# Attention loop: the engine that evacuates the probs-times-values bank, and the schedule of the first value matmuls of a head

A Trainium2 kernel in raw Bass, reviewed for correctness before it was run.

## The reference

~~~python
import numpy as np
import jax
import jax.numpy as jnp
def _softmax(x, axis=-1):
    return jax.nn.softmax(x, axis=axis)
def _gelu(x):
    return jax.nn.gelu(x, approximate=True)
def _silu(x):
    return jax.nn.silu(x)
def _sigmoid(x):
    return jax.nn.sigmoid(x)
def _layernorm(x, axis=-1, eps=1e-05):
    m = jnp.mean(x, axis=axis, keepdims=True)
    v = jnp.var(x, axis=axis, keepdims=True)
    return (x - m) / jnp.sqrt(v + eps)
def _scatter_add(tgt, idx, src, axis=0):
    return tgt.at[idx].add(src)
def _segment_sum(src, seg, n):
    return jax.ops.segment_sum(src, seg, n)
kernel_name = 'mk_vit_tower_d1_tok_img256_r4_03af98'
def setup_inputs(seed: int=0):
    np.random.seed(seed)
    _w = jnp.asarray
    def _rec_inputs():
        import jax
        import jax.numpy as jnp
        _rk = jax.random.key(seed)
        x = 7.22013e-05 + 1.00017 * jax.random.normal(jax.random.fold_in(_rk, 1), (4, 1, 1024, 64), jnp.float32)
        return x
    x = _rec_inputs()
    def _L0_tok_setup():
        import jax, jax.numpy as jnp
        import numpy as np
        T, D_IN, D_INT, D_OUT, B = (1024, 64, 64, 64, 8)
        key = jax.random.key(seed)
        ks = jax.random.split(key, 12)
        s_in = 1.0 / np.sqrt(D_IN)
        s_int = 1.0 / np.sqrt(D_INT)
        return {'x_batched': jax.random.normal(ks[0], (B, 1, T, D_IN), dtype=jnp.float32), 'd_gamma_batched': jax.random.uniform(ks[1], (T, T), dtype=jnp.float32), 'Wq': jax.random.uniform(ks[2], (D_IN, D_INT), jnp.float32, -s_in, s_in), 'bq': jax.random.uniform(ks[3], (D_INT,), jnp.float32, -s_in, s_in), 'Wk': jax.random.uniform(ks[4], (D_IN, D_INT), jnp.float32, -s_in, s_in), 'bk': jax.random.uniform(ks[5], (D_INT,), jnp.float32, -s_in, s_in), 'Wv': jax.random.uniform(ks[6], (D_IN, D_INT), jnp.float32, -s_in, s_in), 'bv': jax.random.uniform(ks[7], (D_INT,), jnp.float32, -s_in, s_in), 'Wo': jax.random.uniform(ks[8], (D_INT, D_OUT), jnp.float32, -s_int, s_int), 'bo': jax.random.uniform(ks[9], (D_OUT,), jnp.float32, -s_int, s_int), 'prelu_a': jnp.float32(0.25)}
    _L0_tok_all = _L0_tok_setup()
    _L0_tok_in = {k: v for k, v in _L0_tok_all.items() if k in ('d_gamma_batched', 'Wq', 'bq', 'Wk', 'bk', 'Wv', 'bv', 'Wo', 'bo', 'prelu_a')}
    del _L0_tok_all
    def _L0_attn_setup():
        import jax, jax.numpy as jnp
        import numpy as np
        B, N, C, H = (1024, 64, 64, 8)
        key = jax.random.key(seed)
        ks = jax.random.split(key, 6)
        return {'x': jax.random.normal(ks[0], (B, N, C), dtype=jnp.float32), 'qkv_w': jax.random.normal(ks[1], (C, 3 * C), dtype=jnp.float32) * 0.02, 'qkv_b': jax.random.normal(ks[2], (3 * C,), dtype=jnp.float32) * 0.02, 'proj_w': jax.random.normal(ks[3], (C, C), dtype=jnp.float32) * 0.02, 'proj_b': jax.random.normal(ks[4], (C,), dtype=jnp.float32) * 0.02, 'rpb_table': jax.random.normal(ks[5], (2 * N - 1, H), dtype=jnp.float32) * 0.02}
    _L0_attn_all = _L0_attn_setup()
    _L0_attn_in = {k: v for k, v in _L0_attn_all.items() if k in ('qkv_w', 'qkv_b', 'proj_w', 'proj_b', 'rpb_table')}
    del _L0_attn_all
    def _L0_ffn_setup():
        import jax, jax.numpy as jnp
        import numpy as np
        E = 8
        K = 2
        D = 64
        H = 128
        DOUT = 64
        EPS = 1e-05
        key = jax.random.key(seed)
        ks = jax.random.split(key, 9)
        s = 0.02
        return {'x': jax.random.normal(ks[0], (4, 2048, D), jnp.float32), 'gamma': 1.0 + 0.05 * jax.random.normal(ks[1], (D,), jnp.float32), 'beta': 0.05 * jax.random.normal(ks[2], (D,), jnp.float32), 'Wr': 0.01 * jax.random.normal(ks[3], (D, E), jnp.float32), 'br': jnp.zeros((E,), jnp.float32), 'W1': s * jax.random.normal(ks[4], (E, D, H), jnp.float32), 'b1': s * jax.random.normal(ks[5], (E, H), jnp.float32), 'W2': s * jax.random.normal(ks[6], (E, H, DOUT), jnp.float32), 'b2': s * jax.random.normal(ks[7], (E, DOUT), jnp.float32)}
    _L0_ffn_all = _L0_ffn_setup()
    _L0_ffn_in = {k: v for k, v in _L0_ffn_all.items() if k in ('gamma', 'beta', 'Wr', 'br', 'W1', 'b1', 'W2', 'b2')}
    del _L0_ffn_all
    return {'x': x, 'L0_tok_d_gamma_batched': _L0_tok_in['d_gamma_batched'], 'L0_tok_Wq': _L0_tok_in['Wq'], 'L0_tok_bq': _L0_tok_in['bq'], 'L0_tok_Wk': _L0_tok_in['Wk'], 'L0_tok_bk': _L0_tok_in['bk'], 'L0_tok_Wv': _L0_tok_in['Wv'], 'L0_tok_bv': _L0_tok_in['bv'], 'L0_tok_Wo': _L0_tok_in['Wo'], 'L0_tok_bo': _L0_tok_in['bo'], 'L0_tok_prelu_a': _L0_tok_in['prelu_a'], 'L0_attn_qkv_w': _L0_attn_in['qkv_w'], 'L0_attn_qkv_b': _L0_attn_in['qkv_b'], 'L0_attn_proj_w': _L0_attn_in['proj_w'], 'L0_attn_proj_b': _L0_attn_in['proj_b'], 'L0_attn_rpb_table': _L0_attn_in['rpb_table'], 'L0_ffn_gamma': _L0_ffn_in['gamma'], 'L0_ffn_beta': _L0_ffn_in['beta'], 'L0_ffn_Wr': _L0_ffn_in['Wr'], 'L0_ffn_br': _L0_ffn_in['br'], 'L0_ffn_W1': _L0_ffn_in['W1'], 'L0_ffn_b1': _L0_ffn_in['b1'], 'L0_ffn_W2': _L0_ffn_in['W2'], 'L0_ffn_b2': _L0_ffn_in['b2']}
def reference(x, L0_tok_d_gamma_batched, L0_tok_Wq, L0_tok_bq, L0_tok_Wk, L0_tok_bk, L0_tok_Wv, L0_tok_bv, L0_tok_Wo, L0_tok_bo, L0_tok_prelu_a, L0_attn_qkv_w, L0_attn_qkv_b, L0_attn_proj_w, L0_attn_proj_b, L0_attn_rpb_table, L0_ffn_gamma, L0_ffn_beta, L0_ffn_Wr, L0_ffn_br, L0_ffn_W1, L0_ffn_b1, L0_ffn_W2, L0_ffn_b2):
    import jax
    import jax.numpy as jnp
    def _L0_tok_ref(x_batched, d_gamma_batched, Wq, bq, Wk, bk, Wv, bv, Wo, bo, prelu_a):
        import jax, jax.numpy as jnp
        import numpy as np
        T, D_IN, D_INT, D_OUT, B = (1024, 64, 64, 64, 8)
        x = x_batched.reshape(x_batched.shape[0], T, D_IN)
        q = x @ Wq + bq
        k = x @ Wk + bk
        v = x @ Wv + bv
        scores = jnp.einsum('btd,bsd->bts', q, k)
        retained = jnp.einsum('bts,bsd->btd', d_gamma_batched * scores, v)
        y = retained @ Wo + bo
        out = jnp.where(y >= 0, y, prelu_a * y)
        return out
    def _L0_attn_ref(x, qkv_w, qkv_b, proj_w, proj_b, rpb_table):
        import jax, jax.numpy as jnp
        import numpy as np
        B, N, C, H = (1024, 64, 64, 8)
        Bw, Nw, Cd = x.shape
        nh = rpb_table.shape[1]
        dh = Cd // nh
        scale = dh ** (-0.5)
        qkv = (x @ qkv_w + qkv_b).reshape(Bw, Nw, 3, nh, dh)
        q, k, v = (qkv[:, :, 0], qkv[:, :, 1], qkv[:, :, 2])
        attn = jnp.einsum('bnhd,bmhd->bhnm', q * scale, k)
        coords = jnp.arange(Nw)
        rel_idx = coords[:, None] - coords[None, :] + (Nw - 1)
        bias = jnp.transpose(rpb_table[rel_idx], (2, 0, 1))
        attn = jax.nn.softmax(attn + bias[None], axis=-1)
        out = jnp.einsum('bhnm,bmhd->bnhd', attn, v).reshape(Bw, Nw, Cd)
        return out @ proj_w + proj_b
    def _L0_ffn_ref(x, gamma, beta, Wr, br, W1, b1, W2, b2):
        import jax, jax.numpy as jnp
        import numpy as np
        E = 8
        K = 2
        D = 64
        H = 128
        DOUT = 64
        EPS = 1e-05
        mu = jnp.mean(x, axis=-1, keepdims=True)
        var = jnp.mean(jnp.square(x - mu), axis=-1, keepdims=True)
        xn = (x - mu) * jax.lax.rsqrt(var + EPS) * gamma + beta
        logits = jnp.einsum('bsd,de->bse', xn, Wr) + br
        top_vals, top_idx = jax.lax.top_k(logits, K)
        w = jax.nn.softmax(top_vals, axis=-1)
        w_full = jnp.einsum('bsk,bske->bse', w, jax.nn.one_hot(top_idx, E, dtype=w.dtype))
        y = jnp.zeros(x.shape[:-1] + (DOUT,), x.dtype)
        for e in range(E):
            h = jax.nn.gelu(jnp.einsum('bsd,dh->bsh', xn, W1[e]) + b1[e], approximate=False)
            y_e = jnp.einsum('bsh,hd->bsd', h, W2[e]) + b2[e]
            y = y + y_e * w_full[..., e, None]
        return y
    h = _L0_tok_ref(x, L0_tok_d_gamma_batched, L0_tok_Wq, L0_tok_bq, L0_tok_Wk, L0_tok_bk, L0_tok_Wv, L0_tok_bv, L0_tok_Wo, L0_tok_bo, L0_tok_prelu_a)
    h = h + _L0_attn_ref(_layernorm(h, axis=-1), L0_attn_qkv_w, L0_attn_qkv_b, L0_attn_proj_w, L0_attn_proj_b, L0_attn_rpb_table)
    h = h + _L0_ffn_ref(_layernorm(h, axis=-1), L0_ffn_gamma, L0_ffn_beta, L0_ffn_Wr, L0_ffn_br, L0_ffn_W1, L0_ffn_b1, L0_ffn_W2, L0_ffn_b2)
    return h
_drawn_inputs = setup_inputs
def setup_inputs(seed=0):
    import zlib
    import numpy as np
    out = dict(_drawn_inputs(seed))
    spreads = {'L0_ffn_br': (0.0, 0.8)}
    factors = {'L0_tok_bo': 34.095,
     'L0_attn_qkv_w': 25.08,
     'L0_attn_qkv_b': 64.0,
     'L0_attn_proj_w': 23.877,
     'L0_attn_proj_b': 64.0,
     'L0_attn_rpb_table': 200.0,
     'L0_ffn_gamma': 8.0,
     'L0_ffn_beta': 21.542,
     'L0_ffn_Wr': 8.0,
     'L0_ffn_W1': 8.0,
     'L0_ffn_b1': 64.0,
     'L0_ffn_W2': 8.0,
     'L0_ffn_b2': 64.0}
    for name, (base, spread) in spreads.items():
        noise = np.random.default_rng([zlib.crc32(name.encode()), seed]).standard_normal(out[name].shape)
        drawn = base * np.exp(spread * noise) if base else spread * noise
        out[name] = jnp.asarray(drawn.astype(out[name].dtype))
    for name, factor in factors.items():
        out[name] = (out[name] * factor).astype(out[name].dtype)
    return out
~~~

## The kernel before

This version passed the check below.

Parts that the change does not touch are left out, as marked.

~~~python
import math
import numpy as np
import concourse.bass as bass
from concourse import mybir
from contextlib import ExitStack
def vit_tower_kernel(nc, x_t, gamma_t, tok_pack, aug_pack, up_pack, wide_pack, b2_rows, rpb_rev, out):
    fp32 = mybir.dt.float32
    bf16 = mybir.dt.bfloat16
    ALU = mybir.AluOpType
    ACT = mybir.ActivationFunctionType
    AX = mybir.AxisListType.X
    P = 128
    D, N_ALL = x_t.shape
    T = gamma_t.shape[0]
    B = N_ALL // T
    NT = T // P
    HALF = T // 2
    NH, RPB = rpb_rev.shape
    DH = D // NH
    G = B * NH
    PARTS = 3
    E = b2_rows.shape[0] // PARTS
    HID = wide_pack.shape[0]
    TERMS = 6
    ROWS = TERMS * DH
    UPPER = P // 2
    MAXROWS = ROWS + PARTS
    RING = 4
    VC = 32
    FW = 2 * P
    CH = 512
    NCH = N_ALL // CH
    WARM = (5, 2, 2)
    EPS = 1e-5
    SCALE = float(DH) ** -0.5
    LOWEST = -3.0e38
    UNITS = B * E
    TILES = (slice(0, (B - 1) * NT), slice((B - 1) * NT, B * NT))
    ds = bass.ds
    qk_scratch = nc.dram_tensor("qk_parts", [2, G, DH, TERMS, T], bf16).ap()
    v_scratch = nc.dram_tensor("v_padded", [G, P, NT * VC], fp32).ap()
    o_scratch = nc.dram_tensor("outputs", [G, VC, T], fp32).ap()
    r_scratch = nc.dram_tensor("inverse_sums", [G, T], fp32).ap()
    m_scratch = nc.dram_tensor("maxima", [2, P * VC], bf16).ap()
    f_scratch = nc.dram_tensor("bias_parts", [G, PARTS, FW], bf16).ap()
    out_v = out.rearrange("(n p) d -> p n d", p=P)
    ctx = ExitStack()
    with ctx:
        def sb(name, shape, dt):
            return ctx.enter_context(nc.sbuf_tensor(name, shape, dt))
        def sem(name):
            return ctx.enter_context(nc.semaphore(name))
# ... lines 53 to 55 left out
        A = D + 1
# ... lines 57 to 66 left out
        UPS = E * HID
# ... lines 68 to 124 left out
        SQ = VC
        max_p = sb("max_p", [P, 2, SQ], bf16)
        max_t = sb("max_t", [P, 2, SQ], bf16)
        o_t = sb("o_t", [P, 2, 2 * P], fp32)
        sums = sb("sums", [P, B, D], fp32)
        inverse = sb("inverse", [P, B, D], fp32)
# ... lines 131 to 156 left out
        ps = ctx.enter_context(nc.psum_tensor("ps", [P, 8, 512], fp32))
# ... lines 158 to 220 left out
        exp_done = [sem(f"exp_done{i}") for i in range(2)]
        pv_done = [sem(f"pv_done{i}") for i in range(4)]
        o_copied = [sem(f"o_copied{u}") for u in range(RING)]
        o_stored = [sem(f"o_stored{i}") for i in range(2)]
        sums_loaded = [sem(f"sums_loaded{i}") for i in range(2)]
        sums_inverted = sem("sums_inverted")
# ... lines 227 to 260 left out
        N_OPERANDS = 5
        N_MAX_ROWS = 16
        S1A, S2A, PVB = 0, 4, 7
        def key_bank(s, j):
            return S2A + (2 if j else s % 2)
        Q_TERMS = (slice(0, 3), slice(3, 6, 2), slice(4, 5))
        K_TERMS = (slice(2, 5), slice(0, 6, 5), slice(1, 2))
# ... lines 268 to 275 left out
        def _(sp):
# ... lines 277 to 297 left out
            sp.dma_start(up_w[:, 0:UPS + E], up_pack).then_inc(up_loaded, 16)
            for counter in (*exp_done, *pv_done, *o_copied, *max_turned, *o_stored):
                sp.sem_inc(counter, 1)
            sp.wait_ge(f_ready, 1)
# ... lines 302 to 327 left out
            def store_output(copied, par, g, u):
                sp.wait_ge(o_copied[u], copied)
                sp.dma_start(o_scratch[ds(g, 1), :, :].rearrange("o x (j q) -> o j x q", j=4), o_t[:, par, :]
                             ).then_inc(o_stored[par], 16)
            def load_sums(b):
                sp.dma_start(sums[:, b, :], o_scratch[NH * b:NH * (b + 1), DH, :].rearrange("h (r q) -> h r q", q=D)
# ... lines 334 to 377 left out
            sp.wait_ge(v_stored, 16 * B)
            def attend_sp(it, first, last):
                for u in range(RING):
                    loads = not (first and u == 0) and not (last and u > 0)
                    if last and u == 0:
                        for i in range(2):
                            sp.wait_ge(o_stored[i], 16 * (G - NH) // 2 + 1)
                        for b in range(B - 1):
                            load_sums(b)
# ... lines 387 to 392 left out
                    def outputs_and_values():
                        if not (first and u == 0):
                            store_output(it + (2 if u else 1), (u - 1) % 2, it * RING + (u - 1), (u - 1) % RING)
                        if loads:
# ... lines 397 to 409 left out
            for i in range(2):
                sp.wait_ge(o_stored[i], 16 * G // 2 + 1)
            load_sums(B - 1)
            store_inverse(B - 1)
            load_inverse(B - 1)
            for b in range(B):
                halves = 2 if b == B - 1 else 1
                rows = NT // halves
                for i in range(halves):
                    sp.wait_ge(out_ready, b + 1 + i)
                    cols = slice(NT // 2 // halves * i, NT // 2 // halves * (i + 1))
                    for j in range(2):
                        first = NT * b + NT // 2 * j
                        sp.dma_start(out_v[:, first + cols.start:first + cols.stop, :],
                                     out_s[b % 2][:, NT // 2 * j + cols.start:NT // 2 * j + cols.stop, :]
                                     ).then_inc(out_stored[b % 2], 16)
# ... lines 426 to 522 left out
        def _(act):
            A = nc.scalar
# ... lines 525 to 533 left out
                    act.wait_ge(tok_scored, (b - 1) * NT)
                A.activation(k_t[:, b % 2, :], flat(5, 7), ACT.Identity, bias=bk_c).then_inc(k_copied, 1)
            def leave_q(b):
                act.wait_ge(q_projected, b + 1)
                if b >= 2:
                    act.wait_ge(tok_scored, (b - 1) * NT)
                A.activation(q_t[:, b % 2, :], ps[:, 7, :], ACT.Identity, bias=bq_c).then_inc(q_copied, 1)
            def leave_ret(n):
                act.wait_ge(tok_summed, (n + 1) * NT)
                act.wait_ge(y_turned, n)
                A.activation(ret_t[:, :], ps[:, 4, :], ACT.Copy).then_inc(ret_copied, 1)
            def leave_hn(n):
                act.wait_ge(hn_turned, n + 1)
                act.wait_ge(vv_done, n)
                A.activation(hn_t[:, :], ps[:, turn_bank(n), :], ACT.Copy).then_inc(hn_t_copied, 1)
            def high_part(n):
                act.wait_ge(qk_done, n + 1)
                act.wait_ge(bias_copied, 2)
                act.wait_ge(qk_stored[0], n * 2 * 16)
                A.activation(qk_h[:, :], flat(5, 7), ACT.Identity, bias=qk_bias[:, 0:1]).then_inc(qk_h_ready, 1)
            def middle_part(n):
                act.wait_ge(qk_r_ready, n + 1)
                act.wait_ge(qk_stored[1], n * 2 * 16)
                A.activation(qk_m[:, :], qk_rest[:, :], ACT.Copy).then_inc(qk_m_ready, 1)
            def leave_vv(n):
                act.wait_ge(vv_done, n + 1)
                act.wait_ge(v_stored, n * 16)
                for j in range(2):
                    last = A.activation(
                        v_pad[:, :, NT // 2 * j:NT // 2 * (j + 1), 0:DH].rearrange("p h m c -> p m h c"),
                        ps[:, 5 + j, 0:HALF // 2].rearrange("p (m h c) -> p m h c", h=NH, c=DH), ACT.Copy)
                last.then_inc(v_pad_ready, 1)
            act.wait_ge(folded, 1)
            A.activation(w_fold[:, :], ps[:, 3, 0:P + 3 * D], ACT.Copy).then_inc(folded_copied, 1)
            leave_k(0)
            leave_q(0)
            for b in range(B):
                if b >= 1:
                    leave_ret(b - 1)
                if b >= 2:
                    leave_hn(b - 2)
                    high_part(b - 2)
                    middle_part(b - 2)
                    leave_vv(b - 2)
                if b + 1 < B:
                    leave_k(b + 1)
                    leave_q(b + 1)
                if b == 0:
                    act.wait_ge(bias_turned, 1)
                    act.wait_ge(tables_ready, 1)
                    A.activation(qk_bias[:, :], ps[:, 7, 0:1], ACT.Identity, scale=qk_scale[:, 0:1]).then_inc(bias_copied, 1)
                    A.activation(av_b[:, :], ps[0:D, 7, P:2 * P], ACT.Copy).then_inc(bias_copied, 1)
                    act.wait_ge(bias_spread, 1)
                    A.activation(proj_bb[:, :], ps[:, 7, 2 * P:2 * P + D], ACT.Copy).then_inc(bias_kept, 1)
                if b >= 1:
                    square(b - 1)
            leave_ret(B - 1)
            leave_hn(B - 2)
            high_part(B - 2)
            square(B - 1)
            middle_part(B - 2)
            leave_vv(B - 2)
            leave_hn(B - 1)
            high_part(B - 1)
            middle_part(B - 1)
            leave_vv(B - 1)
            def output_copy(it, g, u):
                v = (u - 1) % RING
                act.wait_ge(pv_done[3], g * (NT // 4) + 1)
                act.wait_ge(o_stored[v % 2], it * 32 + 16 * (-1, 0, 0, 1)[u] + 1)
                A.activation(o_t[:, v % 2, :], ps[:, PVB, 0:2 * P], ACT.Copy).then_inc(o_copied[v], 1)
            def attend_act(it, first, last):
                for u in range(RING):
                    g = it * RING + u
                    for s in range(NT):
                        for j in range(2):
                            act.wait_ge(s2_ready, g * (2 * NT) + (2 * s + j + 1))
                            if j == 0:
                                act.wait_ge(pv_done[s % 4], g * (NT // 4) + (s // 4 + 1))
                            A.activation(probs[:, s % 4, HALF * j:HALF * (j + 1)], ps[:, key_bank(s, j), :],
                                         ACT.Exp).then_inc(exp_done[j], 1)
                        if s == 1 and not (first and u == 0):
                            output_copy(it, g, u)
            attend_act(0, True, False)
            with act.Fori(1, G // RING - 1) as it:
                attend_act(it, False, False)
            attend_act(G // RING - 1, False, True)
            output_copy(G // RING, G, 0)
            act.wait_ge(gap_ready, 1)
            A.activation(e_gap[:, TILES[0]], gap[:, TILES[0]], ACT.Exp).then_inc(e_gap_ready, 1)
            def gelu(k):
                act.wait_ge(up_done, k + 1)
                if k >= 2:
                    act.wait_ge(hid_scaled, k - 1)
                bank, e = up_bank(k), k % E
                A.activation(hid[:, k % 2, :], ps[:, bank:bank + 2, :].rearrange("p a n -> p (a n)"),
                             ACT.Gelu, bias=b1_s[:, e:e + 1]).then_inc(gelu_done, 1)
            def leave_ye(b):
                act.wait_ge(down_done, E * (b + 1))
                act.wait_ge(ffn_done, b)
                if b < B - 1:
                    A.activation(ye_t, ps[:, 6, :], ACT.Copy).then_inc(ye_copied, 1)
                    return
                for i in range(2):
                    cols = slice(HALF // 2 * i, HALF // 2 * (i + 1))
                    A.activation(ye_t[:, cols], ps[:, 6, cols], ACT.Copy).then_inc(ye_copied, 1)
            def norm_copy(b):
                act.wait_ge(xn_turned, b + 1)
                A.activation(xf[:, b, :], ps[:, 7, :], ACT.Identity, scale=gam_c, bias=bet_c).then_inc(xf_ready, 1)
            def logits_copy(b):
                act.wait_ge(routed, b + 1)
                act.wait_ge(lg_turned, 2)
                A.activation(lg_t[0:UPPER, 0, :], ps[0:UPPER, 7, :], ACT.Copy).then_inc(lg_t_copied, 1)
            def weights_copy(b):
                act.wait_ge(w_turned, 2)
                A.activation(wt[:, b, :], ps[:, 7, :].bitcast(bf16)[:, 0:HALF], ACT.Copy).then_inc(w_t_copied, 1)
            WITHIN = {E + 1: (leave_ye, 0), E + 3: (norm_copy, B - 1), E + 5: (logits_copy, B - 1),
                      2 * E + 1: (leave_ye, 1), 2 * E + 4: (weights_copy, B - 1), 3 * E + 1: (leave_ye, 2)}
            act.wait_ge(pv_done[0], G * (NT // 4) + 1)
            for k in range(UNITS):
                if k == 1:
                    act.wait_ge(pv_done[1], G * (NT // 4) + 1)
                gelu(k)
                if k in WITHIN:
                    stage, b = WITHIN[k]
                    stage(b)
            leave_ye(B - 1)
        @block.vector
        def _(dve):
            V = nc.vector
            def chain(counter, base):
                count = [0]
                def step(ins):
                    count[0] += 1
                    ins.then_inc(counter, 1)
                    dve.wait_ge(counter, base + count[0])
                return step
            V.memset(sq[:, :, :], 0.0).then_inc(warm_ready, 1)
            dve.wait_ge(tok_w_loaded, 2 * 16)
            V.tensor_copy(bv_b[:, :], bv_c[0:D, :].to_broadcast([D, P])).then_inc(bv_spread, 1)
            V.memset(half_pow[:, :], -0.5)
            V.memset(zeros[:, :], 0.0)
            V.memset(qk_scale[0:D, :], SCALE)
            V.memset(qk_scale[D:P, :], 1.0).then_inc(tables_ready, 1)
            for e in range(E):
                V.memset(rank[:, :, e:e + 1], float(E - e))
            def small_tables():
                dve.wait_ge(aug_loaded, 3 * 16)
                V.tensor_scalar(qkv_w[:, 0:D], qkv_w[:, 0:D], SCALE, None, ALU.mult).then_inc(qk_scaled, 1)
                dve.wait_ge(small_loaded, 3 * 16)
                dve.wait_ge(pads_ready, 1)
                step = chain(dve_seq, 0)
                step(V.tensor_scalar(f_diff[:, P:P + RPB], rpb_s[:, :], rpb_s[:, 0:1], None, ALU.subtract))
                step(V.tensor_copy(f_p[:, 0, :], f_diff[:, :]))
# ... lines 688 to 726 left out
            def turn_maxima(n, par, sent):
                dve.wait_ge(max_split, n + 1)
                if sent is not None:
                    for j in range(2):
                        dve.wait_ge(max_rows[sent[0]][j], sent[1])
# ... lines 732 to 769 left out
                dve.wait_ge(qk_h_ready, n + 1)
                dve.wait_ge(qk_l_ready, n)
                V.scalar_tensor_tensor(out=qk_rest[:, :], in0=ps[:, 5:7, :].rearrange("p a n -> p (a n)"),
                                       scalar=qk_bias[:, 0:1], in1=qk_h[:, :], op0=ALU.add,
                                       op1=ALU.subtract).then_inc(qk_r_ready, 1)
            def low_part(n):
                dve.wait_ge(qk_r_ready, n + 1)
                dve.wait_ge(qk_m_ready, n + 1)
                dve.wait_ge(qk_stored[2], n * 2 * 16)
                V.tensor_tensor(qk_l[:, :], qk_rest[:, :], qk_m[:, :], ALU.subtract).then_inc(qk_l_ready, 1)
            leave_v(0)
            for b in range(B):
                for s in range(NT):
                    gate(b, s)
                    if b == 0 and s == 5:
                        small_tables()
                    if b >= 2 and s == 2:
                        rest_part(b - 2)
                    if b >= 2 and s == 3:
                        low_part(b - 2)
                    if b >= 1 and s == 4:
                        activate(b - 1)
                    if b >= 1 and s == 5:
                        first_center(b - 1)
                    if b >= 1 and s == 6:
                        norm_var(b - 1)
                    if b + 1 < B and s == NT - 1:
                        leave_v(b + 1)
                    if b >= 1 and s == NT - 1:
                        norm_scale(b - 1)
            def first_maxima(a, z):
                for i in range(a, z):
                    row_max(i // NT, i % NT, i // NT)
            first_maxima(0, 2)
            activate(B - 1)
            first_center(B - 1)
            rest_part(B - 2)
            norm_var(B - 1)
            norm_scale(B - 1)
            first_maxima(2, 3)
            low_part(B - 2)
            first_maxima(3, 4)
            rest_part(B - 1)
            first_maxima(4, 8)
            turn_maxima(0, 0, None)
            low_part(B - 1)
            first_maxima(8, 2 * NT)
            def invert_sums(b):
                dve.wait_ge(sums_loaded[b // (B - 1)], 16 * (1 if b == B - 1 else B - 1))
                V.reciprocal(inverse[:, b, :], sums[:, b, :]).then_inc(sums_inverted, 1)
            def add_residual(b):
                h_b = h_all[:, NT * b:NT * (b + 1), :]
                dve.wait_ge(proj_done, b + 1)
                dve.wait_ge(h_biased, b + 1)
                V.tensor_tensor(h_b, h_b, ps[:, proj_bank(b), :].rearrange("p (m d) -> p m d", d=D),
                                ALU.add).then_inc(res_seq, 1)
            def center(b):
                dve.wait_ge(res_seq, b + 1)
                norm_center(h_all[:, NT * b:NT * (b + 1), :], B + b)
            def variance(b):
                norm_var(B + b)
            def scale(b):
                norm_scale(B + b)
            def norm_affine(b):
                dve.wait_ge(xn_turned, b + 1)
                V.tensor_scalar(xf[:, b, :], ps[:, 1, :], gam_c, bet_c, ALU.mult, ALU.add).then_inc(xf_ready, 1)
            def attend_dve(it, first, last):
                for u in range(RING):
                    g = it * RING + u
                    for s in range(NT):
                        if not (last and u >= RING - 2):
                            if s == 0:
                                dve.wait_ge(max_split, g + 1)
                            row_max(g + 2, s, u % 2)
                        if s == 0 and not (last and u == RING - 1):
                            turn_maxima(g + 1, (u + 1) % 2, None if first and u == 0 else
                                        ((u + 1) % 2, it * (2 * N_MAX_ROWS) + (u + 1) // 2 * N_MAX_ROWS))
                        if last and (u, s) == (0, 5):
                            for b in range(B - 1):
                                invert_sums(b)
            attend_dve(0, True, False)
            with dve.Fori(1, G // RING - 1) as it:
                attend_dve(it, False, False)
            attend_dve(G // RING - 1, False, True)
            for stage, b in ((add_residual, 0), (center, 0), (add_residual, 1), (center, 1), (variance, 0),
                             (add_residual, 2), (scale, 0), (variance, 1), (norm_affine, 0), (center, 2),
                             (scale, 1), (variance, 2), (norm_affine, 1), (scale, 2), (norm_affine, 2)):
                stage(b)
            step = chain(route_seq, 0)
            def tiles(m, h):
                return m[:, TILES[h]]
            def tiles_e(m, h):
                return m[:, TILES[h], :]
            def over_e(m, h):
                return tiles(m, h).rearrange("p (m o) -> p m o", o=1).to_broadcast([P, TILES[h].stop - TILES[h].start, E])
            def first_of(logits, top, hot, h):
                step(V.tensor_reduce(tiles(top, h), tiles_e(logits, h), AX, ALU.max))
                step(V.tensor_tensor(tiles_e(eq, h), tiles_e(logits, h), over_e(top, h), ALU.is_equal))
                step(V.tensor_tensor(tiles_e(eq, h), tiles_e(eq, h), tiles_e(rank, h), ALU.mult))
                step(V.tensor_reduce(tiles(rk, h), tiles_e(eq, h), AX, ALU.max))
                step(V.tensor_tensor(tiles_e(hot, h), tiles_e(rank, h), over_e(rk, h), ALU.is_equal))
            def logits_copy(k):
                rows = slice(0, UPPER) if k else slice(0, P)
                dve.wait_ge(routed, 2 + k)
                V.tensor_copy(lg_t[rows, k, :], ps[rows, k, :]).then_inc(lg_t_copied, 1)
            def logits_bias(b, of, t):
                lg_v = of.rearrange("p (c t x) -> p c t x", t=t, x=VC)[:, :, :, 0:E]
                br_v = br_b.rearrange("p (c t e) -> p c t e", c=1, t=1).to_broadcast([P, NT // 2, t, E])
                V.tensor_tensor(lg[:, NT * b:NT * b + t * NT // 2, :].rearrange("p (t c) e -> p c t e", t=t), lg_v, br_v,
                                ALU.add).then_inc(lg_read, 1)
            def route_first(h):
                dve.wait_ge(lg_turned, 2 + h)
                if h:
                    logits_bias(B - 1, ps[:, 7, 0:HALF // 2], 2)
                else:
                    logits_bias(0, ps[:, 0, :], 4)
                    logits_bias(2, ps[:, 1, 0:HALF // 2], 2)
                dve.wait_ge(lg_read, 2 + h)
                first_of(lg, top1, hot1, h)
            def route_second(h):
                step(V.scalar_tensor_tensor(out=tiles_e(lg2, h), in0=tiles_e(hot1, h), scalar=LOWEST,
                                            in1=tiles_e(lg, h), op0=ALU.mult, op1=ALU.add))
                first_of(lg2, top2, hot2, h)
                V.tensor_tensor(tiles(gap, h), tiles(top2, h), tiles(top1, h), ALU.subtract).then_inc(gap_ready, 1)
            def route_weights(h):
                dve.wait_ge(e_gap_ready, h + 1)
                step(V.tensor_scalar(tiles(den, h), tiles(e_gap, h), 1.0, None, ALU.add))
                step(V.reciprocal(tiles(w_top1, h), tiles(den, h)))
                step(V.tensor_tensor(tiles(w_top2, h), tiles(w_top1, h), tiles(e_gap, h), ALU.mult))
                step(V.tensor_tensor(tiles_e(hot1, h), tiles_e(hot1, h), over_e(w_top1, h), ALU.mult))
                step(V.tensor_tensor(tiles_e(hot2, h), tiles_e(hot2, h), over_e(w_top2, h), ALU.mult))
                step(V.tensor_tensor(tiles_e(w_full, h), tiles_e(hot1, h), tiles_e(hot2, h), ALU.add))
            def route_parts(h):
                batches = slice(0, B - 1) if h == 0 else slice(B - 1, B)
                n = batches.stop - batches.start
                for j in range(2):
                    p0, p1, p2 = (w_p[:, batches, :, j, E * i:E * (i + 1)] for i in range(PARTS))
                    full, rest = (tiles_e(m, h).rearrange("p (b j c) e -> p b j c e", b=n, j=2)[:, :, j]
                                  for m in (w_full, w_rest))
                    step(V.tensor_copy(p0, full))
                    step(V.tensor_tensor(rest, full, p0, ALU.subtract))
                    step(V.tensor_copy(p1, rest))
                    last = V.tensor_tensor(p2, rest, p1, ALU.subtract)
                    if j == 0:
                        step(last)
                last.then_inc(w_split, 1)
            def weights_copy():
                dve.wait_ge(w_turned, 1)
                V.tensor_copy(wt[:, 0:B - 1, :].rearrange("p b n -> p (b n)"),
                              ps[:, 0:2, :].rearrange("p a n -> p (a n)").bitcast(bf16)[:, 0:(B - 1) * HALF]
                              ).then_inc(w_t_copied, B - 1)
# ... lines 921 to 927 left out
            def residual(b, half):
# ... lines 929 to 931 left out
                dve.wait_ge(ffn_done, b + 1 + half)
                if b >= 2 and not half:
                    dve.wait_ge(out_stored[b % 2], 16 * 2)
                ye_v = ps[:, bank, P * cols.start:P * cols.stop].rearrange("p (c j d) -> p j c d", j=2, d=D)
# ... lines 936 to 938 left out
            WITHIN = {1: [(invert_sums, B - 1)], E - 1: [(add_residual, B - 1), (center, B - 1)],
# ... lines 940 to 955 left out
        def _(pe):
# ... lines 957 to 1148 left out
            def scores_by_key(s, u, j):
                corner = s == NT - 1 and j == 0
                rows = slice(UPPER * j, UPPER * j + MAXROWS)
                last = mm(ps[:, key_bank(s, j), :], k_ring[rows, u, P * s:P * (s + 1)],
                          q_ring[rows, u, HALF * j:HALF * (j + 1)], start=True, stop=not corner)
                if corner:
                    for i in range(PARTS):
                        last = mm(ps[:, key_bank(s, j), 0:P], x_ring[:, u, i, :], flip_b[:, :], start=False,
                                  stop=(i == PARTS - 1))
                last.then_inc(s2_ready, 1)
            def values(it, g, m, u):
                if m == 0 and not (isinstance(g, int) and g == 0):
                    pe.wait_ge(o_copied[(u - 1) % RING], it + (2 if u else 1))
                for j in range(2):
                    pe.wait_ge(exp_done[j], g * NT + (m + 2))
                for j in range(4):
                    last = mm(ps[VC * j:VC * (j + 1), PVB, 0:2 * P], v_ring[:, u, m, :],
                              probs[:, m % 4, 2 * P * j:2 * P * (j + 1)], start=(m == 0), stop=(m == NT - 1))
                last.then_inc(pv_done[m % 4], 1)
            def project_attention(b):
                pe.wait_ge(ao_scaled, b + 1)
# ... lines 1170 to 1192 left out
                last.then_inc(xn_turned, 1)
            def logits(b):
                pe.wait_ge(up_loaded, 16)
                pe.wait_ge(xf_ready, B - 1 if b == 2 else b + 1)
                bank = (0, 0, 1, 7)[b]
                for j in range(2):
                    t, rows = (2 * b + j) % 4 if b < 2 else j, slice(UPPER * j, UPPER * (j + 1))
                    last = mm(ps[VC * t:VC * (t + 1), bank, :], up_w[rows, UPS:UPS + VC], xf[rows, b, :],
                              start=True, stop=True)
                last.then_inc(routed, 1)
            def turn_logits(h):
                if h == 0:
                    pe.wait_ge(lg_t_copied, 1)
                    turn_four(0, lg_t[:, 0, :], lg_turned)
                pe.wait_ge(lg_t_copied, 2 + h)
                for c in range(NT // 2):
                    last = nc.tensor.transpose(ps[:, 7 if h else 1, 2 * VC * c:2 * VC * (c + 1)],
                                               lg_t[0:UPPER, 0 if h else 1, P * c:P * (c + 1)],
                                               ident[0:UPPER, 0:UPPER])
                last.then_inc(lg_turned, 1)
            def turn_weights(h):
                pe.wait_ge(w_split, h + 1)
                if h:
                    pe.wait_ge(out_ready, 2)
                for b in range(B - 1) if h == 0 else (B - 1,):
                    for c in range(NT // 2):
                        to = ps[:, 7 if h else b // 2, :].bitcast(bf16)
                        first = HALF * (b % 2 if h == 0 else 0) + P * c
                        last = nc.tensor.transpose(to[:, first:first + P],
                                                   w_p[:, b, c, :, :].rearrange("p j x -> p (j x)"), ident_b[:, :])
                last.then_inc(w_turned, 1)
            WITHIN = {(2, 1): [(project_attention, 0)], (2, 2): [(project_attention, 1)],
                      (2, 4): [(project_attention, 2)], (2, 6): [(turn_norm, 0)], (3, 1): [(turn_norm, 1), (logits, 0)],
                      (3, 3): [(turn_norm, 2), (logits, 1)], (3, 5): [(logits, 2)], (3, 7): [(turn_logits, 0)]}
            def attend_pe(it, first, last):
                for u in range(RING):
                    g = it * RING + u
                    ahead = not (last and u >= RING - 2)
                    start, end = first and u == 0, last and u == RING - 1
                    v = (u + 1) % RING
                    pe.wait_ge(values_loaded[u], it * 16 + 16)
                    if ahead:
                        pe.wait_ge(operands[(u + 2) % RING],
                                   (it + (u + 2) // RING) * (16 * N_OPERANDS) + 16 * N_OPERANDS)
                    if start:
                        pe.wait_ge(max_rows[u][0], N_MAX_ROWS)
                        scores_by_key(0, u, 0)
                    for s in range(NT):
                        if s == NT - 1 and not end:
                            pe.wait_ge(max_rows[v % 2][0], it * (2 * N_MAX_ROWS) + ((u + 1) // 2 + 1) * N_MAX_ROWS)
                        if s == 0:
                            pe.wait_ge(max_rows[u % 2][1], it * (2 * N_MAX_ROWS) + (u // 2 + 1) * N_MAX_ROWS)
                        for j in range(2):
                            pe.wait_ge(exp_done[j], g * NT + (s + 1))
                        scores_by_key(s, u, 1)
                        if s + 1 < NT:
                            scores_by_key(s + 1, u, 0)
                        elif not end:
                            scores_by_key(0, v, 0)
                        if ahead:
                            scores_upper(g + 2, s, (u + 2) % RING)
                            scores_lower(g + 2, s, (u + 2) % RING)
                        if s == 0 and not start:
                            values(it, g - 1, NT - 2, (u - 1) % RING)
                        if s == 1 and not start:
                            values(it, g - 1, NT - 1, (u - 1) % RING)
                        if s > 1:
                            values(it, g, s - 2, u)
                        for stage, b in WITHIN.get((u, s), []) if last else []:
                            stage(b)
            attend_pe(0, True, False)
            with pe.Fori(1, G // RING - 1) as it:
                attend_pe(it, False, False)
            attend_pe(G // RING - 1, False, True)
            for m in (NT - 2, NT - 1):
                values(G // RING - 1, G - 1, m, RING - 1)
            def up(k):
                b, e, bank = k // E, k % E, up_bank(k)
                if k == 0:
                    pe.wait_ge(res_seq, B - 1)
                if k == 1:
                    pe.wait_ge(w_t_copied, B - 1)
                if k >= 2:
                    pe.wait_ge(gelu_done, k - 1)
                if e == 0:
                    pe.wait_ge(xf_ready, b + 1)
                for j in range(2):
                    rows = slice(UPPER * j, UPPER * (j + 1))
                    last = mm(ps[:, bank + j, :], up_w[rows, HID * e:HID * (e + 1)], xf[rows, b, :],
                              start=True, stop=True)
                last.then_inc(up_done, 1)
            def spread(k):
                b, e = k // E, k % E
                if k:
                    pe.wait_ge(hid_scaled, k)
                if e == 0:
                    pe.wait_ge(w_t_copied, max(b + 1, B - 1))
                for j in range(2):
                    rows = slice(UPPER * j, UPPER * (j + 1))
                    last = mm(ps[:, 4 + j, :], pick[rows, e, :], wt[rows, b, :], start=True, stop=True)
                last.then_inc(spread_done, 1)
            def down(k):
                b, e = k // E, k % E
                pe.wait_ge(hid_scaled, k + 1)
                if e == 0:
                    pe.wait_ge(ye_copied, b)
                    for i in range(PARTS):
                        mm(ps[:, 6, :], b2_p[:, i, :, :].rearrange("p j d -> p (j d)"), wt[:, b, :],
                           start=(i == 0), stop=False)
                for j in range(2):
                    last = mm(ps[D * j:D * (j + 1), 6, :], w2_s[:, e, :], hid_w[:, k % 2, HALF * j:HALF * (j + 1)],
                              start=False, stop=(e == E - 1))
                last.then_inc(down_done, 1)
            def finish(b):
                if b == 0:
                    pe.wait_ge(res_seq, B)
                if b == 1:
                    pe.wait_ge(lg_read, 3)
                if b == 2:
                    pe.wait_ge(w_t_copied, B)
                if b == B - 1:
                    pe.wait_ge(out_ready, B - 1)
                pe.wait_ge(ye_copied, b + 1)
                if b < B - 1:
                    turn_four(7, ye_t, ffn_done)
                    return
                for half in range(2):
                    pe.wait_ge(ye_copied, b + 1 + half)
                    for c in range(NT // 4 * half, NT // 4 * (half + 1)):
                        last = nc.tensor.transpose(ps[:, 0 if half else 7, P * c:P * (c + 1)], ye_t[:, P * c:P * (c + 1)],
                                                   ident[:, :])
                    last.then_inc(ffn_done, 1)
            pe.wait_ge(b2_ready, 2)
            for j in range(2):
                pe.wait_ge(exp_done[j], G * NT + 1)
            WITHIN = {E - 1: (project_attention, B - 1), E + 1: (finish, 0), E + 3: (turn_norm, B - 1),
# ... lines 1329 to 1343 left out
def kernel(**inputs):
# ... lines 1345 to 1376 left out
    for name, v in arrays.items():
        v = np.ascontiguousarray(v)
        feeds[name] = v
        args.append(nc.dram_tensor(name, v.shape, mybir.dt.from_np(v.dtype), kind="ExternalInput").ap())
    out = nc.dram_tensor("out", (x.size // x.shape[-1], x.shape[-1]), mybir.dt.float32, kind="ExternalOutput").ap()
# ... lines 1382 to 1385 left out
~~~

## The change

The copy of each head's finished output out of PSUM bank `PVB` moves from ScalarE, which is loaded with the exponentials, to VectorE, at the same point of the head (step 1), with the same waits and counter. The first value matmul of a head moves from step 2 to step 3, beside the second one. This gives VectorE a step to finish its row maximum and the copy before TensorE needs the bank again. ScalarE's stream in the loop is then exponentials only.

~~~diff
--- before.py
+++ after.py
@@ -596,13 +596,8 @@
             leave_hn(B - 1)
             high_part(B - 1)
             middle_part(B - 1)
             leave_vv(B - 1)
-            def output_copy(it, g, u):
-                v = (u - 1) % RING
-                act.wait_ge(pv_done[3], g * (NT // 4) + 1)
-                act.wait_ge(o_stored[v % 2], it * 32 + 16 * (-1, 0, 0, 1)[u] + 1)
-                A.activation(o_t[:, v % 2, :], ps[:, PVB, 0:2 * P], ACT.Copy).then_inc(o_copied[v], 1)
             def attend_act(it, first, last):
                 for u in range(RING):
                     g = it * RING + u
                     for s in range(NT):
@@ -611,15 +606,12 @@
                             if j == 0:
                                 act.wait_ge(pv_done[s % 4], g * (NT // 4) + (s // 4 + 1))
                             A.activation(probs[:, s % 4, HALF * j:HALF * (j + 1)], ps[:, key_bank(s, j), :],
                                          ACT.Exp).then_inc(exp_done[j], 1)
-                        if s == 1 and not (first and u == 0):
-                            output_copy(it, g, u)
             attend_act(0, True, False)
             with act.Fori(1, G // RING - 1) as it:
                 attend_act(it, False, False)
             attend_act(G // RING - 1, False, True)
-            output_copy(G // RING, G, 0)
             act.wait_ge(gap_ready, 1)
             A.activation(e_gap[:, TILES[0]], gap[:, TILES[0]], ACT.Exp).then_inc(e_gap_ready, 1)
             def gelu(k):
                 act.wait_ge(up_done, k + 1)
@@ -832,8 +824,13 @@
                 norm_scale(B + b)
             def norm_affine(b):
                 dve.wait_ge(xn_turned, b + 1)
                 V.tensor_scalar(xf[:, b, :], ps[:, 1, :], gam_c, bet_c, ALU.mult, ALU.add).then_inc(xf_ready, 1)
+            def output_copy(it, g, u):
+                v = (u - 1) % RING
+                dve.wait_ge(pv_done[3], g * (NT // 4) + 1)
+                dve.wait_ge(o_stored[v % 2], it * 32 + 16 * (-1, 0, 0, 1)[u] + 1)
+                V.tensor_copy(o_t[:, v % 2, :], ps[:, PVB, 0:2 * P]).then_inc(o_copied[v], 1)
             def attend_dve(it, first, last):
                 for u in range(RING):
                     g = it * RING + u
                     for s in range(NT):
@@ -843,15 +840,18 @@
                             row_max(g + 2, s, u % 2)
                         if s == 0 and not (last and u == RING - 1):
                             turn_maxima(g + 1, (u + 1) % 2, None if first and u == 0 else
                                         ((u + 1) % 2, it * (2 * N_MAX_ROWS) + (u + 1) // 2 * N_MAX_ROWS))
+                        if s == 1 and not (first and u == 0):
+                            output_copy(it, g, u)
                         if last and (u, s) == (0, 5):
                             for b in range(B - 1):
                                 invert_sums(b)
             attend_dve(0, True, False)
             with dve.Fori(1, G // RING - 1) as it:
                 attend_dve(it, False, False)
             attend_dve(G // RING - 1, False, True)
+            output_copy(G // RING, G, 0)
             for stage, b in ((add_residual, 0), (center, 0), (add_residual, 1), (center, 1), (variance, 0),
                              (add_residual, 2), (scale, 0), (variance, 1), (norm_affine, 0), (center, 2),
                              (scale, 1), (variance, 2), (norm_affine, 1), (scale, 2), (norm_affine, 2)):
                 stage(b)
@@ -1255,9 +1255,11 @@
                         if s == 0 and not start:
                             values(it, g - 1, NT - 2, (u - 1) % RING)
                         if s == 1 and not start:
                             values(it, g - 1, NT - 1, (u - 1) % RING)
-                        if s > 1:
+                        if s == 3:
+                            values(it, g, 0, u)
+                        if s > 2:
                             values(it, g, s - 2, u)
                         for stage, b in WITHIN.get((u, s), []) if last else []:
                             stage(b)
             attend_pe(0, True, False)
~~~

## The check

The check is the build for the chip, then a run in the instruction-level simulator with its race detector on. The run must end, and the outputs must be finite and agree with the reference within bounds. The ways it can end:

A. it passes
B. a data race: two accesses to the same memory (SBUF, PSUM or DRAM) that nothing orders, a PSUM bank conflict among them
C. a semaphore race: a wait that different increments can meet, or an increment or clear that is not ordered with a wait and can change what the wait sees
D. deadlock or hang: instructions wait on each other for ever, whether the build finds the cycle, the simulator stops, or the run times out
E. NaN or inf turns up in an output or on the way
F. wrong values: finite, but they differ from the reference by more than the check allows
G. a read of memory that was never written or still holds another tile's data, or an access out of bounds
H. the build refuses the kernel: no space, an operand or instruction that the hardware rules do not allow, or a check of the builder such as low-precision accumulation
I. the chip stops the program with an error

## The review, before the run

Sizes: B=4, NH=8, G=32, RING=4, NT=8. The trips are it=0, the `Fori` over 1..6, and a peeled last trip it=7 with g=28..31.

**Bank 7 (`PVB`) in steady state.** TensorE writes it in `values`; VectorE now reads it.
- The read waits on `pv_done[3] >= g*2+1`. That is the initial 1 plus two increments per head, so it means m=7 of head g-1 is complete.
- The next `start=True` write waits on `o_copied[(u-1)%RING] >= it + (2 if u else 1)`. With the initial 1, that is exactly the copy of head g-1.
- Both directions are ordered, so there is no bank conflict here.

**`o_t` and its store.** The wait `it*32 + 16*(-1,0,0,1)[u] + 1` is unchanged and still guards the two halves. SP still waits on `o_copied` before the store. SP raises `o_copied` before `o_stored` in its initial loop, and the first copy waits for `o_stored >= 1`. VectorE's increments therefore come after SP's.

**Value schedule.** At s=3, m=0 and then m=1 are issued; s=4..7 issue m=2..5; m=6 and 7 spill into the next head. Every m is issued once and in order. The exponential of step 4 reuses `probs` slot 0 and waits for `pv_done[0] >= g*2+2`. TensorE supplies that at s=3 and does not wait for that exponential until s=5. This is safe.

**VectorE in ordinary trips.** `row_max(g+2, 1)` needs scores that TensorE issues at s=1. The copy needs `values(g-1, 7)`, issued straight after them. TensorE needs the copy only at s=3. There is no cycle.

**Values, dtypes, space.** The copy is fp32 PSUM to fp32 SBUF with the same shapes, and VectorE may read PSUM. Nothing new is allocated.

**Last trip: the place that deserves the least trust.** VectorE no longer has row maxima for u=2 and u=3 there. Before the change its last duty in the loop was `turn_maxima(31, ...)` at (u,s)=(2,0). It then went on to `add_residual(0)`, `center`, `scale` and `norm_affine` while TensorE was still in heads 30 and 31. TensorE's table depends on that overlap: `(2, 6): [(turn_norm, 0)]`, `(3, 1): [(turn_norm, 1), (logits, 0)]`, and so on up to `(3, 7)`.

VectorE's program order now holds three more waits on `pv_done[3]` between `turn_maxima(31, ...)` and `add_residual(0)`:
- u=2: `pv_done[3] >= 61`, met by `values(29, 7)` at TensorE (2,1).
- u=3: `pv_done[3] >= 63`, met by `values(30, 7)` at TensorE (3,1).
- `output_copy(G // RING, G, 0)`: `pv_done[3] >= 65`, met by `values(31, 7)`, which TensorE issues after `attend_pe` returns.

TensorE cannot get that far.
- `logits(0)` at (3,1) executes `pe.wait_ge(xf_ready, 1)`.
- In this phase `xf_ready` is raised only by VectorE's `norm_affine`. ScalarE's `norm_copy` handles only batch B-1, in the later GELU phase, and SP's initial increments do not include `xf_ready`.
- `norm_affine(0)` stands after the final `output_copy` in VectorE's stream.

VectorE therefore waits for TensorE to finish head 31, while TensorE waits inside the last trip for VectorE's normalisation.

It probably stops earlier. `turn_norm(0)` at (2,6) should wait for `scale(0)`, although its wait is not shown. That would leave TensorE in head 30 and VectorE at the u=3 copy. The `logits` wait closes the cycle on visible code either way.

ScalarE cannot break it: its remaining exponentials need TensorE scores, and its tail waits on VectorE's `gap_ready`. SP's remaining stores need `o_copied`. Before the change this copy sat on ScalarE, which has no part in that normalisation chain.

No earlier failure is visible. The first seven trips balance, and `invert_sums` at (0,5) needs only heads 0..23, which were copied long before.

Chances: A 3%, B 1%, C 1%, D 93%, E 0%, F 1%, G 0%, H 1%, I 0%.

Forecast: D.

## The result

The version deadlocked.

~~~text
DeadlockException: Deadlock detected!
simulate(): machine quiescent with 38 timeline(s) still parked — deadlock:
  core 0 I-1432: parked on SemWait { wait: SyncWait { sync_type: semaphore, id: 182, ant_name: Some("s2_ready"), wait_mode: sem_ge_imm, wait_value: Some(488), wait_reg: None }, receive_overhead_ns: 8 }
  core 0 I-1434: parked on DeviceAcquire { device: Engine { engine: Activation, component: WAIT_STAGE }, role: OTHER, parts: DeviceParts { mask: 65535, mode: 0 } }
  core 0 I-2271: parked on SemWait { wait: SyncWait { sync_type: semaphore, id: 188, ant_name: Some("pv_done3"), wait_mode: sem_ge_imm, wait_value: Some(63), wait_reg: None }, receive_overhead_ns: 11 }
  core 0 I-4415: parked on DeviceAcquire { device: Engine { engine: PE, component: WAIT_STAGE }, role: OTHER, parts: DeviceParts { mask: 65535, mode: 0 } }
  core 0 I-4415: parked on SemWait { wait: SyncWait { sync_type: semaphore, id: 230, ant_name: Some("res_seq"), wait_mode: sem_ge_imm, wait_value: Some(1), wait_reg: None }, receive_overhead_ns: 29 }
  core 0 I-4416: parked on DeviceAcquire { device: Engine { engine: PE, component: WAIT_STAGE }, role: OTHER, parts: DeviceParts { mask: 65535, mode: 0 } }
  core 0 I-4417: parked on DeviceAcquire { device: Engine { engine: PE, component: WAIT_STAGE }, role: OTHER, parts: DeviceParts { mask: 65535, mode: 0 } }
  core 0 I-4418: parked on DeviceAcquire { device: Engine { engine: PE, component: WAIT_STAGE }, role: OTHER, parts: DeviceParts { mask: 65535, mode: 0 } }
  core 0 I-4420: parked on DeviceAcquire { device: Engine { engine: PE, component: WAIT_STAGE }, role: OTHER, parts: DeviceParts { mask: 65535, mode: 0 } }
  core 0 I-4421: parked on DeviceAcquire { device: Engine { engine: PE, component: WAIT_STAGE }, role: OTHER, parts: DeviceParts { mask: 65535, mode: 0 } }
  core 0 I-4422: parked on DeviceAcquire { device: Engine { engine: PE, component: WAIT_STAGE }, role: OTHER, parts: DeviceParts { mask: 65535, mode: 0 } }
  core 0 I-4423: parked on DeviceAcquire { device: Engine { engine: PE, component: WAIT_STAGE }, role: OTHER, parts: DeviceParts { mask: 65535, mode: 0 } }
  core 0 I-479: parked on SemWait { wait: SyncWait { sync_type: semaphore, id: 191, ant_name: Some("o_copied2"), wait_mode: sem_ge_imm, wait_value: Some(9), wait_reg: None }, receive_overhead_ns: 0 }
  core 0 I-705: parked on SemWait { wait: SyncWait { sync_type: semaphore, id: 139, ant_name: Some("xc_ready"), wait_mode: sem_ge_imm, wait_value: Some(5), wait_reg: None }, receive_overhead_ns: 8 }
  Core 0: PE waits for DVE, DVE waits for PE.
[cut]
~~~

## The repair

A later version passed the same check. Against the failing version:

~~~diff
--- before.py
+++ after.py
@@ -591,32 +591,40 @@
             leave_hn(B - 2)
             high_part(B - 2)
             square(B - 1)
             middle_part(B - 2)
             leave_vv(B - 2)
             leave_hn(B - 1)
             high_part(B - 1)
             middle_part(B - 1)
             leave_vv(B - 1)
+            def output_copy(it, g, u):
+                v = (u - 1) % RING
+                act.wait_ge(pv_done[3], g * (NT // 4) + 1)
+                act.wait_ge(o_stored[v % 2], it * 32 + 16 * (-1, 0, 0, 1)[u] + 1)
+                A.activation(o_t[:, v % 2, :], ps[:, PVB, 0:2 * P], ACT.Copy).then_inc(o_copied[v], 1)
             def attend_act(it, first, last):
                 for u in range(RING):
                     g = it * RING + u
                     for s in range(NT):
                         for j in range(2):
                             act.wait_ge(s2_ready, g * (2 * NT) + (2 * s + j + 1))
                             if j == 0:
                                 act.wait_ge(pv_done[s % 4], g * (NT // 4) + (s // 4 + 1))
                             A.activation(probs[:, s % 4, HALF * j:HALF * (j + 1)], ps[:, key_bank(s, j), :],
                                          ACT.Exp).then_inc(exp_done[j], 1)
+                        if s == 1 and last and u == RING - 1:
+                            output_copy(it, g, u)
             attend_act(0, True, False)
             with act.Fori(1, G // RING - 1) as it:
                 attend_act(it, False, False)
             attend_act(G // RING - 1, False, True)
+            output_copy(G // RING, G, 0)
             act.wait_ge(gap_ready, 1)
             A.activation(e_gap[:, TILES[0]], gap[:, TILES[0]], ACT.Exp).then_inc(e_gap_ready, 1)
             def gelu(k):
                 act.wait_ge(up_done, k + 1)
                 if k >= 2:
                     act.wait_ge(hid_scaled, k - 1)
                 bank, e = up_bank(k), k % E
                 A.activation(hid[:, k % 2, :], ps[:, bank:bank + 2, :].rearrange("p a n -> p (a n)"),
                              ACT.Gelu, bias=b1_s[:, e:e + 1]).then_inc(gelu_done, 1)
@@ -835,28 +843,27 @@
                     g = it * RING + u
                     for s in range(NT):
                         if not (last and u >= RING - 2):
                             if s == 0:
                                 dve.wait_ge(max_split, g + 1)
                             row_max(g + 2, s, u % 2)
                         if s == 0 and not (last and u == RING - 1):
                             turn_maxima(g + 1, (u + 1) % 2, None if first and u == 0 else
                                         ((u + 1) % 2, it * (2 * N_MAX_ROWS) + (u + 1) // 2 * N_MAX_ROWS))
-                        if s == 1 and not (first and u == 0):
+                        if s == 1 and not (first and u == 0) and not (last and u == RING - 1):
                             output_copy(it, g, u)
                         if last and (u, s) == (0, 5):
                             for b in range(B - 1):
                                 invert_sums(b)
             attend_dve(0, True, False)
             with dve.Fori(1, G // RING - 1) as it:
                 attend_dve(it, False, False)
             attend_dve(G // RING - 1, False, True)
-            output_copy(G // RING, G, 0)
             for stage, b in ((add_residual, 0), (center, 0), (add_residual, 1), (center, 1), (variance, 0),
                              (add_residual, 2), (scale, 0), (variance, 1), (norm_affine, 0), (center, 2),
                              (scale, 1), (variance, 2), (norm_affine, 1), (scale, 2), (norm_affine, 2)):
                 stage(b)
             step = chain(route_seq, 0)
             def tiles(m, h):
                 return m[:, TILES[h]]
             def tiles_e(m, h):
                 return m[:, TILES[h], :]
~~~

## Which parts matter

Each of these was run through the same check:

- only the part of the repair at lines 600 to 600 (from `def attend_act(it, first, last):`) of the failing version: deadlocked, as before
- only the part of the repair at lines 844 to 844 (from `if s == 1 and not (first and u == 0):`) of the failing version: deadlocked, as before
- only the part of the repair at lines 853 to 853 (from `output_copy(G // RING, G, 0)`) of the failing version: deadlocked, as before
- the repair without its part at lines 610 to 610 (from `attend_act(0, True, False)`) of the failing version: deadlocked, as before
- the repair without its part at lines 614 to 614 (from `act.wait_ge(gap_ready, 1)`) of the failing version: deadlocked, as before
- the repair without its part at lines 844 to 844 (from `if s == 1 and not (first and u == 0):`) of the failing version: deadlocked, as before

## Why

**The fault.** The change puts all output copies on VectorE, in the row-maximum loop and, for the last head, just after it. In the last trip (it=7, heads 28 to 31) VectorE runs `output_copy(it, g, u)` at u=2 and u=3, then `output_copy(G // RING, G, 0)`. Only after those does it reach `add_residual(0)`, which raises `res_seq`. TensorE needs that stage while it is still inside the last trip.

**Where each engine stands, from the message.**
- VectorE waits for `pv_done3` >= 63. The copy waits for `g * (NT // 4) + 1`, and 31*2+1 = 63. This is the u=3 copy, which evacuates head 30. The u=2 wait, 61, has been met.
- ScalarE waits for `s2_ready` >= 488. That is 30*16 + 2*3 + 1 + 1, so head 30, s=3, j=1. Its earlier wait for 487 was met. TensorE has therefore issued `scores_by_key(s + 1, u, 0)` in step (2,2) and not `scores_by_key(s, u, 1)` in step (2,3).
- TensorE is parked on `res_seq` >= 1. After the scores of (2,2), the only work left in that step is `(2, 2): [(project_attention, 1)]`. The wait itself must be in lines left out.
- `o_copied2` >= 9 is the store of head 30, with `it + 2` = 9. It waits behind the missing copy.

**The cycle, in code order.** On VectorE, the u=3 copy stands before `add_residual(0)`. On TensorE, the `res_seq` wait at (2,2) stands before `values(it, g - 1, NT - 1, ...)` at (3,1), which finishes head 30 and raises `pv_done[3]` to 63. VectorE waits for TensorE's later matmul, and TensorE waits for VectorE's later residual. The message says so: "PE waits for DVE, DVE waits for PE."

Before the change these copies were on ScalarE, so VectorE went straight from `turn_maxima` at (2,0) to the residuals.

**The repair.** It returns the copies of heads 30 and 31 to ScalarE. The new condition `not (last and u == RING - 1)` takes the u=3 copy off VectorE, and the deletion after the loop takes the final one off.

VectorE's last remaining copy is at u=2. It needs `values(29, 7)`, which TensorE issues at (2,1), before its wait at (2,2). ScalarE's copy at (3,1) follows the exponentials of that step. TensorE needs it only at (3,3), for `values(it, g, 0, u)`. This removes the cycle; it does not hide it.

**What the runs of parts show.**
- Without the part at 844, VectorE keeps the u=3 copy and the kernel deadlocks even though the final copy has left VectorE. By reading, the u=3 copy is enough.
- The part at 853 alone also leaves the u=3 copy on VectorE; by reading, it deadlocks for the same reason.
- Without the part at 610 nobody copies head 30, so `o_copied[2]` never reaches 9. Without the part at 614 nobody copies head 31. Both deadlock. By reading, the cause is a missing increment, not the original cycle; their messages are not shown.
- The part at 600 alone only defines a function.

The full repair without the part at 853 was not run. By reading, VectorE would wait for 65, which comes after TensorE's `pe.wait_ge(xf_ready, ...)` in `logits` at (3,1), so it would deadlock too.

The moved first value matmul (`if s == 3:`) has nothing to do with the fault: the passing version keeps it. It also keeps the VectorE copies in the other trips and at u=0 to 2 of the last.

The evidence does not show the line of the `res_seq` wait, nor which engine waits for `xc_ready` >= 5.

## On a chip

It would hang on a chip as well: the waits are semaphore waits in the engines' own streams, and neither VectorE nor TensorE can reach the increment that the other needs. The Trainium skill's "Debugging Trainium Hangs" lists an unsatisfiable set of semaphore waits as a cause of kernel hangs; the run on a chip is not shown.

## The review in hindsight

The review was right in letter and in cause. The deciding step was to list what VectorE's program order now holds before `add_residual(0)` in the last trip (waits for 61, 63 and 65) and to set that against TensorE's `WITHIN` table, which consumes those stages inside the same trip.

It predicted VectorE stopped "at the u=3 copy" and TensorE "in head 30", and the message bears out both.

It closed the cycle on the visible `xf_ready` wait at (3,1) and guessed `turn_norm(0)` at (2,6) as the earlier stop. The run stopped sooner, at a `res_seq` wait that the counts place at (2,2). That wait is in lines left out, so the review could not have quoted it.

## What to carry to other kernels

When a copy moves from one engine to another, check what follows it in the new engine's stream, most of all in a peeled last trip where that engine used to run ahead. A wait that balances by count in every ordinary trip can still stand in front of an increment that the producer needs first. List the new waits in code order and find, for each, whether the producer must pass a wait on this same engine before it can meet them. When work is split between two engines, check that every item is still done by one of them: leaving out either ScalarE copy of the repair also deadlocked.
